# A change to a kernel

A Trainium2 kernel in Tile. Each change is traced through the code before it is run; then its result is given, and at the end why.

## The inputs

From the reference program:

~~~python
kernel_name = 'mk_cond_resid_d1_seqx_r2_26c2ff'
_drawn_inputs = setup_inputs
def setup_inputs(seed: int=0):
    np.random.seed(seed)
    _w = jnp.asarray
    def _rec_inputs():
        import jax
        import jax.numpy as jnp
        _rk = jax.random.key(seed)
        x = -0.000125 + 0.9999 * jax.random.normal(jax.random.fold_in(_rk, 1), (32, 512, 512), jnp.float32)
        _lenS = 512 - jax.random.randint(jax.random.fold_in(_rk, 7), (32,), 0, max(1, 512 // 4) + 1, jnp.int32)
        _lenS2 = 512 - jax.random.randint(jax.random.fold_in(_rk, 8), (32,), 0, max(1, 512 // 4) + 1, jnp.int32)
        cond_1024 = -0.00493535 + 1.00056 * jax.random.normal(jax.random.fold_in(_rk, 11), (32, 512), jnp.float32)
        return (x, cond_1024)
    x, cond_1024 = _rec_inputs()
    def _L0_cond_setup():
        import jax, jax.numpy as jnp
        import numpy as np
        import math
        N, T, D, H = (64, 256, 512, 512)
        def lstm_forward(x, h0, Wx, Wh, b):
            Hd = h0.shape[1]
            xW = jnp.einsum('ntd,dg->ntg', x, Wx) + b
            c0 = jnp.zeros_like(h0)
            def step(carry, xw_t):
                prev_h, prev_c = carry
                a = xw_t + prev_h @ Wh
                i = jax.nn.sigmoid(a[:, :Hd])
                f = jax.nn.sigmoid(a[:, Hd:2 * Hd])
                o = jax.nn.sigmoid(a[:, 2 * Hd:3 * Hd])
                g = jnp.tanh(a[:, 3 * Hd:])
                next_c = f * prev_c + i * g
                next_h = o * jnp.tanh(next_c)
                return ((next_h, next_c), next_h)
            (_, _), hs = jax.lax.scan(step, (h0, c0), jnp.swapaxes(xW, 0, 1))
            return jnp.swapaxes(hs, 0, 1)
        key = jax.random.key(seed)
        k1, k2, k3, k4 = jax.random.split(key, 4)
        x = jax.random.normal(k1, (N, T, D), dtype=jnp.float32)
        h0 = jax.random.normal(k2, (N, H), dtype=jnp.float32)
        Wx = jax.random.normal(k3, (D, 4 * H), dtype=jnp.float32) / math.sqrt(D)
        Wh = jax.random.normal(k4, (H, 4 * H), dtype=jnp.float32) / math.sqrt(H)
        b = jnp.zeros((4 * H,), dtype=jnp.float32)
        return {'x': x, 'h0': h0, 'Wx': Wx, 'Wh': Wh, 'b': b}
    _L0_cond_all = _L0_cond_setup()
    _L0_cond_in = {k: v for k, v in _L0_cond_all.items() if k in ('Wx', 'Wh', 'b')}
    del _L0_cond_all
    return {'x': x, 'cond_1024': cond_1024, 'L0_cond_Wx': _L0_cond_in['Wx'], 'L0_cond_Wh': _L0_cond_in['Wh'], 'L0_cond_b': _L0_cond_in['b']}
def setup_inputs(seed=0):
    import zlib
    import numpy as np
    out = dict(_drawn_inputs(seed))
    spreads = {'L0_cond_b': (0.0, 0.1)}
    factors = {}
    for name, (base, spread) in spreads.items():
        noise = np.random.default_rng([zlib.crc32(name.encode()), seed]).standard_normal(out[name].shape)
        drawn = base * np.exp(spread * noise) if base else spread * noise
        out[name] = jnp.asarray(drawn.astype(out[name].dtype))
    for name, factor in factors.items():
        out[name] = (out[name] * factor).astype(out[name].dtype)
    return out
~~~

## The kernel

This version passes the check below. Parts that the changes do not touch are left out, as marked.

~~~python
from bisect import insort
from contextlib import ExitStack
from itertools import count as count_from
import concourse.bass as bass
import concourse.tile as tile
from concourse import mybir
from concourse._compat import with_exitstack
F32 = mybir.dt.float32
AF = mybir.ActivationFunctionType
PSUM = bass.MemoryType.PSUM
DRAM = bass.MemoryType.DRAM
P = 128
B = 32
T = 512
NJ = 4
G = 4
IFG = 3 * P
ROW = 8
NROWS = T // ROW
C = 256
MO = 4
A_OPS = [('add', 2, 3), ('add', 1, 8), ('add', 0, 9), ('add', 6, 7), ('sub', 11, 0), ('sub', 6, 4), ('sub', 13, 2), ('sub', 12, 1), ('add', 1, 3), ('add', 13, 16), ('add', 5, 8), ('add', 3, 5), ('add', 4, 18), ('sub', 6, 0), ('sub', 4, 11), ('add', 5, 22), ('add', 19, 21), ('sub', 7, 19)]
A_OF = [0, 8, 0, 1, 9, 10, 11, 1, 12, 14, 15, 17, 16, 5, 13, 18, 2, 19, 20, 4, 21, 22, 23, 24, 25, 7]
B_OF = [[(2, 1), (3, 1)], [(6, 1)], [(3, 1), (0, -1)], [(4, 1), (6, 1)], [(0, 1), (6, 1)], [(0, 1)], [(1, 1), (3, 1)], [(4, 1), (7, -1)], [(1, 1), (3, 1), (4, 1), (6, 1), (5, -1), (7, -1)], [(3, 1), (0, -1)], [(4, 1), (6, 1), (5, -1), (7, -1)], [(0, 1), (7, -1)], [(4, 1), (0, -1)], [(5, 1)], [(3, 1), (7, -1)], [(1, 1), (6, 1), (2, -1)], [(2, 1), (6, -1)], [(1, 1), (6, 1), (2, -1), (5, -1)], [(2, 1), (1, -1)], [(1, 1)], [(0, 1), (2, 1), (5, 1), (7, 1), (1, -1), (3, -1), (4, -1), (6, -1)], [(1, 1), (3, 1), (7, -1)], [(7, 1)], [(1, 1), (4, 1), (6, 1), (2, -1), (5, -1), (7, -1)], [(4, 1), (7, -1)], [(5, 1), (7, 1), (1, -1), (3, -1)]]
C_OPS = [('sub', 4, 1), ('sub', 26, 3), ('sub', 26, 5), ('sub', 2, 28), ('sub', 3, 28), ('sub', 0, 29), ('sub', 29, 7), ('sub', 6, 32), ('add', 3, 32), ('sub', 33, 8), ('add', 8, 0), ('sub', 9, 27), ('add', 35, 10), ('sub', 11, 7), ('add', 37, 39), ('add', 27, 12), ('add', 39, 12), ('sub', 14, 40), ('sub', 13, 15), ('sub', 1, 15), ('sub', 16, 44), ('add', 1, 16), ('sub', 46, 17), ('sub', 45, 18), ('add', 13, 19), ('sub', 19, 49), ('sub', 20, 2), ('sub', 52, 42), ('sub', 21, 19), ('add', 6, 54), ('add', 14, 55), ('add', 14, 54), ('add', 53, 22), ('add', 55, 22), ('sub', 23, 17), ('add', 56, 60), ('add', 58, 61), ('add', 24, 61), ('add', 52, 63), ('sub', 63, 36), ('sub', 25, 57), ('sub', 25, 65)]
C_OF = [30, 38, 31, 34, 41, 48, 47, 43, 62, 50, 51, 59, 64, 66, 67, 56]
R = len(A_OF)
PAIR_A_OPS = [('add', 0, 1), ('add', 2, 3), ('add', 0, 3), ('sub', 1, 3), ('sub', 2, 0), ('sub', 5, 0), ('sub', 1, 9)]
PAIR_A_OF = [4, 5, 0, 1, 0, 3, 6, 7, 8, 8, 9, 3, 5, 10]
PAIR_B = [22, 5, 19, 13, 14, 12, 11, 24, 2, 16, 26, 17, 18, 1]
PAIR_C_OPS = [('add', 2, 3), ('add', 0, 4), ('add', 1, 4), ('add', 1, 5), ('add', 0, 5), ('add', 18, 6), ('sub', 16, 6), ('add', 19, 7), ('add', 20, 8), ('add', 2, 10), ('add', 23, 9), ('sub', 24, 11), ('add', 23, 12), ('add', 24, 12), ('add', 26, 13)]
PAIR_C_OF = [21, 14, 28, 15, 17, 25, 27, 22]
B_OF.append([(1, 1), (6, 1), (2, -1)])
PER = ROW * MO
HEAD = 6 * ROW
TAIL = 2 * ROW
NSB = (T - HEAD - TAIL) // PER
END = HEAD + NSB * PER
assert END + TAIL == T
LEAD = 25
NODES = 10
FIXED = 160
ROOM = 4300
FIRST_SUMS = 1200
BETWEEN = 1300
HEAD_ROOM = 5000
FILL_ROOM = 3000
HALF_ROOM = 2000
SPACING = 5
LATE_ORDER = (1, 0, 2, 3, (0, (0, 1)), (0, (2, 3)))
COPIED = (23, 24, 25)
SLACK = [2, 2, 2, 8]
PAIR_SLACK = [2, 6]
AHEAD = 5
RAW_FIRST = 4
def rows_by_use():
    found = []
    def visit(v):
        if v < 2 * MO:
            found.append(v // 2)
        else:
            visit(A_OPS[v - 2 * MO][1])
            visit(A_OPS[v - 2 * MO][2])
    for v in A_OF:
        visit(v)
    return list(dict.fromkeys(found))
ROWS_AT = rows_by_use()
PAIR_ROW = 2
UNITS = (
# ... lines 70 to 74 left out
EARLY = 2
RESIDENT = (0, 1, 5)
B_AT = [B_OF.index(b) for b in B_OF]
B_OPS = [
# ... lines 79 to 119 left out
def check_sums():
    value = {b: {b: 1} for b in range(8)}
    for op in B_OPS:
        if isinstance(op, int):
            continue
        n, how, a, b = op
        total = dict(value[a])
        for block, sign in value[b].items():
            total[block] = total.get(block, 0) + (sign if how == "add" else -sign)
        value[8 + n] = {block: sign for block, sign in total.items() if sign}
    for n, terms in enumerate(B_OF):
        assert len(terms) == 1 or value[8 + B_AT[n]] == dict(terms)
check_sums()
PAIR_AT = len(UNITS)
PAIRS = len(PAIR_A_OF)
SECOND_AT = PAIR_AT + PAIRS
OFF = 16
START_STEP = HEAD - LEAD
START = START_STEP + OFF
UNIT_AT = list(range(len(UNITS)))
def second_begin(n):
    return n + n * (START - SECOND_AT - PAIRS) // PAIRS
def begin(n):
    half, at = divmod(n, R // 2)
    return PER // 2 * half + at + (at >= 5) + (at >= 9)
def streamed(n):
    return len(B_OF[n]) > 1 or B_OF[n][0][0] not in RESIDENT
LAST = START + PER * (NSB - 1) + begin(R - 1)
HALVES = LAST + 3 - OFF
LOAD_AT = (2, 14, 15)
WH_AT = {k: 2 + k for k in range(NJ)}
KEPT_AT = (11, 4, 12)
XW_AT = 11
MADE_AHEAD, ON_POOL = 3, 5
MAKES_AT = {2: (1, 2), 9: (0, 1), 10: (2, PAIRS - RAW_FIRST - 1)}
LATE_ROW = END // ROW
LATE_END = END + ROW + 4
LATE_AT = [LAST + 2 + SPACING * u for u in range(NJ + 2)]
LATE_PLAN = (
# ... lines 159 to 164 left out
FILL_FROM, FILL_TO = LAST + 4, T - 3 + OFF
# ... lines 166 to 171 left out
        for _, a, b in a_ops:
# ... lines 173 to 175 left out
        for _, a, b in c_ops:
# ... lines 177 to 180 left out
        for i, (_, a, b) in enumerate(c_ops):
# ... lines 182 to 197 left out
        def done_at(n):
            return begin(n) + 4
# ... lines 200 to 208 left out
class Run:
    def __init__(self, scheme, at, row):
        self.scheme, self.at, self.row = scheme, at, row
CYCLE = Scheme(
    MO, A_OPS, A_OF, list(range(R)), C_OPS, C_OF, begin, lambda n: n % (R // 2) in (4, 8, 12), COPIED, SLACK
)
FIRST_PAIR, SECOND_PAIR = (
# ... lines 216 to 218 left out
RUNS = [Run(FIRST_PAIR, PAIR_AT, PAIR_ROW), Run(SECOND_PAIR, SECOND_AT, PAIR_ROW + 2)] + [
    Run(CYCLE, START + PER * sb, HEAD // ROW + MO * sb) for sb in range(NSB)
]
AT_FIRST = ((4, (4,)), (3, (2, 3)), (2, (7,)), (0, (1,)), (1, (6,)), (0, (5,)))
IN_STEPS = ((4, (4,)), (2, (7,)), (0, (1,)), (1, (6,)), (0, (5,)), (1, (5,)), (3, (2, 3)))
# ... lines 224 to 235 left out
):
    nc = tc.nc
    const = ctx.enter_context(tc.tile_pool(name="const", bufs=1))
    xpool = ctx.enter_context(tc.tile_pool(name="xpool", bufs=7))
    spool = ctx.enter_context(tc.tile_pool(name="spool", bufs=4))
    rpool = ctx.enter_context(tc.tile_pool(name="rpool", bufs=1))
    upool = ctx.enter_context(tc.tile_pool(name="upool", bufs=1))
    opool = ctx.enter_context(tc.tile_pool(name="opool", bufs=2))
    work = ctx.enter_context(tc.tile_pool(name="work", bufs=1))
    dram = ctx.enter_context(tc.tile_pool(name="dram", bufs=1, space=DRAM))
    psum = ctx.enter_context(tc.tile_pool(name="psum", bufs=1, space=PSUM))
    gates = [psum.tile([P, G * P], F32, name=f"gates_{i}") for i in range(2)]
    accs = [psum.tile([P, 2, C], F32, name=f"acc_{i}") for i in range(2)]
    p5 = psum.tile([P, 2, C], F32, name="p5")
    pps = [psum.tile([P, 2, C], F32, name=f"pp_{i}") for i in range(3)]
    bias_t = const.tile([P, G * NJ], F32, name="bias_t")
    bias_sb = const.tile([P, G * P], F32, name="bias_sb")
    h_init = const.tile([P, NJ, B], F32, name="h_init")
    wh_sb = const.tile([P, NJ, NJ, 2 * C], F32, name="wh_sb")
    raw_sb = const.tile([P, 8, 4, C], F32, name="raw_sb")
    raw = [raw_sb[:, i] for i in range(8)]
    tt_sb = const.tile([P, 8, 4, C], F32, name="tt_sb")
    tt_ = [tt_sb[:, i] for i in range(8)]
    rows, xw, stored = {}, {}, {}
    def load_row(i, a=0, b=ROW, queue=nc.sync):
        if i not in rows:
            rows[i] = xpool.tile([P, ROW, NJ, B], F32, name=f"row_{i}", tag="row")
        queue.dma_start(
            out=rows[i][:, a:b].rearrange("p t q b -> p (t q b)"),
            in_=x[i][:, a * P : b * P],
        )
    xr = {}
    def load_residual(t):
        m = xr[t] = xr[t + 1] = opool.tile([P, 2, NJ, B], F32, name=f"xr_{t}", tag="xr")
        i, a = divmod(t, ROW)
        nc.sync.dma_start(
            out=m.rearrange("p t q b -> p (t q b)"),
            in_=x[i][:, a * P : (a + 2) * P],
        )
    load_row(0, 0, 4, nc.scalar)
    load_row(0, 4, 8, nc.scalar)
    c_init = work.tile([P, P], F32, name="c_init", tag="c", bufs=2)
# ... lines 278 to 290 left out
    def load_wh(k):
        nc.sync.dma_start(out=wh_sb[:, k].rearrange("p j c -> p (j c)"), in_=wh[:, k])
    def t_pair(j):
        w, t = raw_sb[:, j::NJ], tt_sb[:, j::NJ]
        return [
            lambda: nc.vector.tensor_sub(t[:, :, 0::3], w[:, :, 1::2], w[:, :, 0:2]),
            lambda: nc.vector.tensor_sub(t[:, :, 1], w[:, :, 3], t[:, :, 0]),
            lambda: nc.vector.tensor_sub(t[:, :, 2], w[:, :, 2], t[:, :, 1]),
        ]
    def t_sums(i):
        w, t = raw[i], tt_[i]
        return [
            lambda: nc.vector.tensor_sub(t[:, 0::3], w[:, 1::2], w[:, 0:2]),
            lambda: nc.vector.tensor_sub(t[:, 1], w[:, 3], t[:, 0]),
            lambda: nc.vector.tensor_sub(t[:, 2], w[:, 2], t[:, 1]),
        ]
    def raw_factor(i, s):
        return raw[i][:, {1: 0, 2: 2, 3: 3}[s]] if s in (1, 2, 3) else tt_[i][:, {4: 2, 5: 0, 6: 1, 7: 3}[s]]
    PLACE = {1: (0, 0), 5: (0, 1), 6: (0, 2), 4: (1, 0), 7: (1, 1), 2: (1, 2), 3: (1, 3)}
    kept = {
        n: (
            dram.tile([P, 3 * C], F32, name=f"keep_a_{n}"),
            dram.tile([P, 4 * C], F32, name=f"keep_b_{n}"),
# ... lines 314 to 317 left out
    def keep(n, parts):
        a, b = kept[n]
        if len(parts) == 2:
            nc.sync.dma_start(out=a, in_=parts[0].rearrange("p n c -> p (n c)"))
            nc.sync.dma_start(out=b, in_=parts[1].rearrange("p n c -> p (n c)"))
            return
        a, b = (t.rearrange("p (n c) -> p n c", c=C) for t in kept[n])
        for to, part in zip((a[:, 0:1], a[:, 1:3], b[:, 0:2], b[:, 2:4]), parts):
            nc.sync.dma_start(out=to, in_=part)
    def parts_of(i):
        return raw[i][:, 0:1], tt_[i][:, 0:2], tt_[i][:, 2:4], raw[i][:, 2:4]
    def ring(n, name):
        return (
            rpool.tile([P, 3, C], F32, name=f"wa_{name}", tag="wa", bufs=3),
            rpool.tile([P, 4, C], F32, name=f"wb_{name}", tag="wb", bufs=4),
        )
    def views(t):
        a, b = t
        return (a[:, 0:1], a[:, 1:3]) + ((b[:, 0:2], b[:, 2:4]) if b is not None else ())
    def sources(u):
        return parts_of(u) if isinstance(u, int) else views(u)
    def combine(engine, to, how, a, b, parts):
        for part in parts:
            fn = engine.tensor_add if how == "add" else engine.tensor_sub
            fn(sources(to)[part], sources(a)[part], sources(b)[part])
    state = {}
    A_PART, B_PART, WHOLE = (0, 1), (2, 3), (0, 1, 2, 3)
    scratch = []
    def scratch_tile(i):
        return xpool.tile([P, ROW, NJ, B], F32, name=f"scratch_{i}", tag="row").rearrange("p t q b -> p (t q b)")
    def scratch_set(a, b):
        return a.rearrange("p (n c) -> p n c", c=C)[:, 0:3], b.rearrange("p (n c) -> p n c", c=C)
    late, stored_sums, waiting = [], set(), []
    def keep_now(n, t):
        keep(n, sources(t) if isinstance(t, int) else t)
        stored_sums.update((n, half) for half in range(2))
    def make_now(engine, t, how, a, b, n=None):
        combine(engine, t, how, a, b, WHOLE)
        if n is not None:
            keep_now(n, t)
    def make_soon(at, t, how, a, b, n):
        push(
            at + 2,
            7 * C + 3 * FIXED,
            lambda: make_now(nc.vector, t, how, a, b, n),
            lambda _: state["window"] >= at,
        )
    pair_factors = {}
    def make_for_pair(m, n, how, a, b):
        job = jobs[PAIR_AT + RAW_FIRST + m]
        assert n == B_AT[PAIR_B[RAW_FIRST + m]]
        def go():
            job.ring = pair_factors[n] = [rpool.tile([P, 3, C], F32, name=f"wa_make_{n}", tag="wa", bufs=3), None]
            combine(nc.gpsimd if m < ON_POOL else nc.vector, job.ring, how, a(), b(), A_PART)
            waiting.append((0 if m >= MADE_AHEAD else KEPT_AT[m], n, job.ring, 0))
        def rest():
            job.ring[1] = rpool.tile([P, 4, C], F32, name=f"wb_make_{n}", tag="wb", bufs=4)
            combine(nc.gpsimd, job.ring, how, a(), b(), B_PART)
            waiting.append((0 if m >= MADE_AHEAD else KEPT_AT[m], n, job.ring, 1))
        if m < MADE_AHEAD:
            go()
            rest()
        elif m < ON_POOL:
            job.first, job.rest = go, rest
        else:
            job.rest = rest
            push(
                job.w - 0.5,
                3 * C + FIXED,
                go,
                lambda _: state["window"] >= job.w - 1 and len(pair_factors) == m,
            )
    def one(u):
        return lambda: u
    def made_for(n):
        return lambda: pair_factors[n]
    PAIR_MAKES = (
        (14, "sub", one(3), one(7)),
        (12, "sub", one(4), one(0)),
        (11, "sub", one(0), one(7)),
        (7, "sub", one(4), one(7)),
        (2, "sub", one(3), one(0)),
        (16, "sub", one(2), one(6)),
        (15, "sub", one(1), made_for(16)),
        (17, "sub", made_for(15), one(5)),
        (18, "sub", one(2), one(1)),
    )
    def head(v):
        for entry in [entry for entry in waiting if entry[0] <= v]:
            waiting.remove(entry)
            _, n, t, half = entry
            nc.sync.dma_start(out=kept[n][half], in_=t[half].rearrange("p n c -> p (n c)"))
            stored_sums.add((n, half))
        pool = nc.gpsimd
        state["window"] = v
        if v == 2:
            rows[PAIR_ROW + 2] = xpool.tile([P, ROW, NJ, B], F32, name=f"row_{PAIR_ROW + 2}", tag="row")
            unit_free.append(rows[PAIR_ROW + 2].rearrange("p (h t) q b -> p h (t q b)", h=2))
            scratch.extend(ring(None, name) for name in ("early_0", "early_1"))
        if v == 4:
            tiles = [scratch_tile(i) for i in range(2)]
            extra.append(tiles[0].rearrange("p (h c) -> p h c", h=2))
            late.append(tiles[1])
            scratch.append(scratch_set(tiles[1], tiles[0]))
            make_now(pool, scratch[2], "add", 4, 6)
            make_now(pool, scratch[1], "sub", scratch[2], 5)
            make_soon(4, scratch[0], "add", 1, 3, 6)
            make_soon(6, scratch[2], "sub", scratch[0], 7, 21)
            make_soon(7, scratch[0], "add", scratch[0], scratch[1], 8)
            make_soon(8, scratch[2], "sub", 5, scratch[2], 25)
        if v == 5:
            keep_now(3, scratch[2])
            make_now(pool, scratch[1], "sub", scratch[1], 7)
        if v == 6:
            keep_now(10, scratch[1])
        if v == 9:
            make_now(pool, scratch[1], "sub", scratch[1], 2)
            make_now(pool, scratch[1], "add", scratch[1], 1)
        if v == 10:
            keep_now(23, scratch[1])
        if v in MAKES_AT:
            lo, hi = MAKES_AT[v]
            for m in range(lo, hi):
                make_for_pair(m, *PAIR_MAKES[m])
        if v == PAIR_AT + 4:
            pair_free.extend(
                spool.tile([P, 2, 2 * C], F32, name=f"slot_h{i}", tag="sums", bufs=2) for i in range(2)
            )
        if v == PAIR_AT + 5:
            pair_free.extend(t for t in unit_free if any(t is u for u in spare + pair_slots))
            pair_free.append(extra[0])
        if v == SECOND_AT - 2:
            scratch[:] = [scratch_set(late[0], scratch_tile(2))]
            make_now(pool, scratch[0], "add", 0, 6, 4)
        if v == SECOND_AT:
            make_now(pool, scratch[0], "add", 2, 3, 0)
        if v == SECOND_AT + 2:
            for t, k in zip(scratch[0], kept[23]):
                nc.sync.dma_start(out=t.rearrange("p n c -> p (n c)"), in_=k)
        if v == SECOND_AT + 3:
            make_now(pool, scratch[0], "sub", 0, scratch[0])
        if v == SECOND_AT + 1:
            keep_now(22, 7)
        if v == SECOND_AT + 2:
            keep_now(1, 6)
        if v == SECOND_AT + 4:
            make_now(pool, scratch[0], "sub", scratch[0], 3, 20)
            free.extend(as_slot(t[4]) for t in (raw, tt_))
        if v == SECOND_AT + 5:
            free.extend(as_slot(t[7]) for t in (raw, tt_))
        if v == SECOND_AT + 6:
            free.extend(as_slot(t[i]) for i in (2, 3, 6) for t in (raw, tt_))
        if v == SECOND_AT + 8:
            assert len(pair_free) == 6
            pair_free[:] = [t for t in pair_free if t is not extra[0]]
            for t in pair_free:
                if any(t is u for u in pair_slots):
                    node_free.extend(pair[:, e] for pair, u in zip(node_pairs[3:], pair_slots) if u is t for e in range(2))
                else:
                    free.append(t)
            pair_free.clear()
    def inner_sums(a, s):
        v = nc.vector
        return [s[:, g] for g in range(4)], [
            lambda: v.tensor_add(s[:, 0], a(1, 0), a(1, 1)),
            lambda: v.tensor_sub(s[:, 1], s[:, 0], a(0, 0)),
            lambda: v.tensor_sub(s[:, 2], a(0, 0), a(1, 0)),
            lambda: v.tensor_sub(s[:, 3], a(0, 1), s[:, 1]),
        ]
    def block(src):
        return lambda g, e: src[:, 4 * g : 4 * g + 4, e]
    def raw_block(i, k):
        return rows[i][:, :, 2 * k : 2 * k + 2]
    due, order = [], count_from(0)
    def push(window, columns, fn, ready):
        insort(due, (window, next(order), columns, fn, ready))
    def run_due(v, room):
# ... lines 495 to 507 left out
    node_pairs = [const.tile([P, 2, ROW, 2, B], F32, name=f"nodes_{i}") for i in range(NODES // 2)]
    node_free = [pair[:, e] for pair in node_pairs[:3] for e in range(2)]
    def node(sb, v):
        if v < 2 * sb.scheme.mo:
            return raw_block(sb.row + v // 2, v % 2)
        return nodes[sb, v]
    def node_done(sb, v):
        if v < 2 * sb.scheme.mo:
            return
        node_uses[sb, v] -= 1
        if node_uses[sb, v] == 0:
            node_free.append(nodes.pop((sb, v)))
    def push_sums(job, sb, n):
        mo, a_ops, a_of = sb.scheme.mo, sb.scheme.a_ops, sb.scheme.a_of
        def want(v):
# ... lines 523 to 527 left out
            node_uses[sb, v] = sb.scheme.node_uses[v]
            def make():
                dst = nodes[sb, v] = node_free.pop(0)
                fn = nc.vector.tensor_add if how == "add" else nc.vector.tensor_sub
                fn(dst, node(sb, a), node(sb, b))
                node_done(sb, a)
                node_done(sb, b)
# ... lines 535 to 542 left out
        def push_sum(i, fn):
            def go():
                s[i] = spool.tile([P, 4, B], F32, name=f"s{i}_{sb.at}_{n}", tag=f"s{i}", bufs=(4, 6, 4, 4)[i])
                fn(nc.vector, block(node(sb, a_of[n])))
            push(
                job.w + i,
                P,
                go,
                lambda v: v + 1 >= job.w + i
                and (a_of[n] < 2 * mo or (sb, a_of[n]) in nodes)
                and (i % 2 == 0 or s[i // 2] is not None),
            )
# ... lines 555 to 558 left out
    def left(a, s, sums):
        if s in (1, 2, 4):
            return a(*{1: (0, 0), 2: (0, 1), 4: (1, 1)}[s])
        return sums[{5: 0, 6: 1, 7: 2, 3: 3}[s]]
    jobs = {}
    count = 0
    def new_job(w, late5=False):
        nonlocal count
        job = Job()
        job.w, job.w5 = w, w + late5
        job.acc = accs[w % 2][:, w // 2 % 2]
        job.pp = pps[2 * count % 3], pps[(2 * count + 1) % 3]
        count += 1
        jobs[w] = job
        return job
    def product(job, s, part=None):
        early = job.w < EARLY
        first = gates[job.w].rearrange("p (n c) -> p n c", c=C) if early else job.pp[0]
# ... lines 577 to 598 left out
        for late, ss in AT_FIRST if v < OFF else IN_STEPS:
# ... lines 600 to 607 left out
        for late, parts in enumerate(LATE_PLAN):
# ... lines 609 to 615 left out
        job = jobs.get(v - 1)
        if job and job.w >= EARLY:
            copy_first(job)
        for job in (jobs.get(v - 1), jobs.get(v - 2)):
# ... lines 620 to 625 left out
    def evacuate_at_first(v):
        finish_halves(v)
        second_sum(v)
        third_sum(v)
        job = jobs.get(v - 1)
        if job and job.w >= EARLY:
            copy_first(job)
            copy_fifth(job)
    def finish_halves(v):
        taken = 0
        for half, late in ((1, 5), (0, 4)):
            job = jobs.get(v - late)
            if job:
                taken += job.finish(half)
        return taken
    def second_sum(v):
        job = jobs.get(v - 2)
        if not job or job.w < EARLY:
            return 0
        nc.vector.tensor_add(job.pu[:, 1], job.acc, job.p5)
        return C + FIXED
    def third_sum(v):
        job = jobs.get(v - 3)
        if not job:
            return 0
        if job.w >= EARLY:
            nc.scalar.copy(job.pp[0], job.pu)
        nc.scalar.copy(job.pp[1][:, 0], job.acc)
        nc.vector.tensor_add(job.pp[1][:, 1], job.acc, job.p5)
        return C + FIXED
    def copy_first(job):
        job.pu = upool.tile([P, 2, C], F32, name=f"pu_{job.w}", tag="pu", bufs=4)
        nc.scalar.copy(job.pu[:, 0], job.acc)
    def copy_fifth(job):
        job.p5 = upool.tile([P, C], F32, name=f"p5_{job.w}", tag="p5", bufs=4)
        nc.scalar.copy(job.p5, p5[:, job.w if job.w < EARLY else 0])
    spare = [const.tile([P, 2, 2 * C], F32, name="slot")]
    free = []
# ... lines 664 to 666 left out
    for run in RUNS:
        run.pool = pair_free if run.scheme is FIRST_PAIR else free
    def as_slot(t):
        return t.rearrange("p (h n) c -> p h (n c)", h=2)
    def store(i, j, f):
        if i not in stored:
            stored[i] = dram.tile([ROW, P, 2 * C], F32, name=f"xw_{i}", tag="xw", bufs=8)
        to = stored[i].rearrange("(g t) p c -> t p g c", g=2)
        for t in range(4):
            nc.sync.dma_start(out=to[t, j * B : (j + 1) * B], in_=f[t * B : (t + 1) * B])
    def store_half(i, h, js, f):
        if i not in stored:
            stored[i] = dram.tile([ROW, P, 2 * C], F32, name=f"xw_{i}", tag="xw", bufs=8)
        to = stored[i].rearrange("(u g t) p c -> u t p g c", u=2, g=2)
        for at, j in enumerate(js):
            for t in range(2):
                lo = (2 * at + t) * B
                nc.sync.dma_start(out=to[h, t, j * B : (j + 1) * B], in_=f[lo : lo + B])
    def half_block(src, h):
        return lambda g, e: src[:, 4 * h + 2 * g : 4 * h + 2 * g + 2, e]
    def half_factors(i, h, js, made):
        return lambda s: [
            (left(half_block(raw_block(i, k), h), s, made[k]), [raw_factor(NJ * k + j, s) for j in js])
            for k in range(2)
        ]
    def finish_unit(job, i, j, pool=unit_free):
        def finish(half):
            if half == 0:
                job.f = pool.pop(0)
# ... lines 696 to 709 left out
    def last_use(sb, v):
        c = sb.scheme
        return [u for u in (c.c_ops[v - c.r][1:] if v >= c.r else ()) if left_uses.get((sb, u)) == 1 and u not in c.c_of]
    def slot(sb, v):
        ends = last_use(sb, v)
        if ends:
            sums[sb, v] = sums[sb, ends[0]]
            moved.add((sb, ends[0]))
        else:
            sums[sb, v] = sb.pool.pop(0)
        left_uses[sb, v] = sb.scheme.uses[v]
    def used(sb, v):
        if (sb, v) in left_uses:
            left_uses[sb, v] -= 1
            if left_uses[sb, v] == 0:
                f = sums.pop((sb, v))
                if (sb, v) not in moved:
                    sb.pool.append(f)
    def put_out(sb, v):
        for at, u in enumerate(sb.scheme.c_of):
            if u == v:
                i, j = divmod(at, NJ)
                store(sb.row + i, j, sums[sb, v])
                used(sb, v)
    def add(c, v):
        return nc.vector.tensor_add if c.c_ops[v - c.r][0] == "add" else nc.vector.tensor_sub
    def finish_late(job, i, j):
        finish = finish_unit(job, i, j, free)
        def both(half):
            return finish(0) + finish(1) if half else 0
        return both
    def finish_product(job, sb, n):
        c = sb.scheme
        def finish(half):
            pp = job.pp[half].rearrange("p n c -> p (n c)")
            if n in c.copied:
# ... lines 746 to 748 left out
            def source(v):
                return pp if v == n else sums[sb, v][:, half]
# ... lines 751 to 764 left out
            for v in c.by_ready[n]:
                if v in c.at_half:
                    put_out(sb, v)
                    continue
                def go(v=v):
                    _, a, b = c.c_ops[v - c.r]
                    slot(sb, v)
                    add(c, v)(sums[sb, v], sums[sb, a], sums[sb, b])
                    used(sb, a)
                    used(sb, b)
                    put_out(sb, v)
# ... lines 776 to 784 left out
    def flat(bank):
        return bank if len(bank.shape) == 2 else bank.rearrange("p n c -> p (n c)")
    def direct(t, bank, qs=range(4), cols=slice(0, 2 * C)):
        i, a = divmod(t, ROW)
        for q in qs:
# ... lines 790 to 799 left out
    def keep_direct(t, bank, room):
        xw[t] = room
        nc.vector.tensor_add(xw[t], flat(bank), bias_sb)
# ... lines 803 to 806 left out
    def tail_room():
        if not node_free:
            f = free.pop(0)
            node_free.extend(f[:, e].rearrange("p (t e b) -> p t e b", t=ROW, e=2) for e in range(2))
        return node_free.pop(0).rearrange("p t e b -> p (t e b)")
# ... lines 812 to 825 left out
    def fill_bias(t):
        xw[t] = upool.tile([P, G * P], F32, name=f"xw_{t}", tag="xw", bufs=4)
        nc.scalar.copy(xw[t], bias_sb)
    def load_xw(t):
        i, a = divmod(t, ROW)
        nc.gpsimd.dma_start(out=xw[t], in_=stored[i][a], accum_op=mybir.AluOpType.add)
    halves = gates[HALVES % 2], gates[(HALVES + 1) % 2]
    HP = P // 2
    def half(a, m):
        return a.rearrange("p (g u) -> p g u", u=P)[:, :, m * HP : (m + 1) * HP]
    def bank_half(m):
        return halves[m][:, 0 : G * HP].rearrange("p (g u) -> p g u", u=HP)
    def seed_half(t, m):
        if t < T:
            nc.scalar.copy(bank_half(m), half(xw[t], m))
    def seed_first(t):
        if t == HALVES:
            seed_half(t, 0)
        elif t < HALVES:
            nc.scalar.copy(gates[t % 2][:, 0:IFG], xw[t][:, 0:IFG])
    def seed_last(t):
        if t == HALVES:
            seed_half(t, 1)
        elif t < HALVES:
            nc.scalar.copy(gates[(t + 1) % 2][:, IFG:], xw[t][:, IFG:])
    state.update(c=c_init, ht=h_init)
    ig = work.tile([P, P], F32, name="ig")
    def h_part(t):
        for g, cols in ((gates[t % 2], slice(0, IFG)), (gates[(t + 1) % 2], slice(IFG, G * P))):
            for k in range(NJ):
                for j in range(NJ):
                    nc.tensor.matmul(
                        g[j * B : (j + 1) * B, cols],
                        state["ht"][:, k, :],
                        wh_sb[:, k, j, cols],
                        start=False,
                        stop=True,
                        skip_group_check=True,
                    )
# ... lines 865 to 877 left out
    def x_last():
        state["x"] = work.tile([P, P], F32, name="x_last")
        nc.vector.transpose(state["x"], xr[T - 1][:, 1].rearrange("p q b -> p (q b)"))
    def cell(t):
        n, tt = divmod(t, ROW)
        s = work.tile([P, G, P], F32, name=f"s_{t}", tag="s")
        fc = work.tile([P, P], F32, name=f"fc_{t}", tag="fc")
        c = work.tile([P, P], F32, name=f"c_{t}", tag="c", bufs=2)
        tc_t, h = ig, fc
        ht = work.tile([P, NJ, B], F32, name=f"ht_{t}", tag="ht", bufs=3)
# ... lines 888 to 900 left out
    def cell_halves(t):
        n, tt = divmod(t, ROW)
        s = work.tile([P, G, P], F32, name=f"s_{t}", tag="s")
        fc = work.tile([P, P], F32, name=f"fc_{t}", tag="fc")
        c = work.tile([P, P], F32, name=f"c_{t}", tag="c", bufs=2)
        ht = work.tile([P, NJ, B], F32, name=f"ht_{t}", tag="ht", bufs=3) if t < T - 1 else None
        us = [slice(m * HP, (m + 1) * HP) for m in range(2)]
        def gates_of(m):
            g, u = bank_half(m), us[m]
            nc.scalar.activation(s[:, 0:2, u], g[:, 0:2], AF.Sigmoid)
            nc.scalar.activation(s[:, 2, u], g[:, 2], AF.Tanh)
            nc.scalar.activation(s[:, 3, u], g[:, 3], AF.Sigmoid)
        def sums_of(m):
            u = us[m]
            nc.vector.tensor_mul(fc[:, u], s[:, 1, u], state["c"][:, u])
            nc.vector.tensor_mul(ig[:, u], s[:, 0, u], s[:, 2, u])
            nc.vector.tensor_add(c[:, u], fc[:, u], ig[:, u])
        def end_of(m):
            u = us[m]
            nc.vector.tensor_mul(fc[:, u], s[:, 3, u], ig[:, u])
            if t == T - 1:
                nc.vector.tensor_add(ig[:, u], fc[:, u], state["x"][:, u])
            else:
                nc.vector.transpose(ht[:, 2 * m : 2 * m + 2].rearrange("p q b -> p (q b)"), fc[:, u])
# ... lines 925 to 944 left out
    def put_step(t):
        n, tt = divmod(t, ROW)
        ht = state["ht"]
        if tt % 2 == 0:
            state["oc"] = opool.tile([P, 2, NJ, B], F32, name=f"oc_{t}", tag="oc")
        (nc.gpsimd if t < T - 3 else nc.vector).tensor_add(state["oc"][:, tt % 2], xr[t][:, tt % 2], ht)
        if tt % 2 == 1 or t == T - 2:
            m = tt % 2 + 1
            nc.sync.dma_start(
                out=out[n][:, (tt + 1 - m) * P : (tt + 1) * P],
                in_=state["oc"][:, 0:m].rearrange("p t q b -> p (t q b)"),
            )
    for u, (i, j) in zip(UNIT_AT, UNITS):
        job = new_job(u)
        job.kind = (i, j)
# ... lines 960 to 964 left out
        job = new_job(w, True)
        job.kind = (None, j)
        job.acc, job.pp = jobs[LATE_AT[0]].acc, jobs[LATE_AT[0]].pp
    head_sums = {}
    def prepare(v):
        job = jobs.get(v)
        ops = []
        if job is None or job.w >= PAIR_AT:
            return ops
        i, j = job.kind
        x = lambda g, e: rows[i][:, 4 * g : 4 * g + 4, e::2]
        if i not in head_sums:
            both = spool.tile([P, 4, 4, 2, B], F32, name=f"s_h{i}", tag="sums", bufs=2)
            head_sums[i], ops = inner_sums(x, both)
        job.factors = lambda s: [
            (left(x, s, head_sums[i])[:, :, k], raw_factor(NJ * k + j, s)) for k in range(2)
        ]
        job.finish = finish_unit(job, i, j)
        job.release = lambda: None
        return ops
    later = [w for w in sorted(jobs) if w >= PAIR_AT]
    def announce(v):
        while later and later[0] <= v + AHEAD:
            job = jobs[later.pop(0)]
            describe(job, *job.kind)
    def describe_half(job, h, js):
        row = LATE_ROW + 1
        if not late_half:
            def begin():
                f = free.pop(0).rearrange("p k (g t b) -> p k g t b", g=8, t=2)
                for k in range(2):
                    made, more = inner_sums(half_block(raw_block(row, k), h), f[:, k, 0:4])
                    late_half.append(made)
                    half_ops.extend(more)
                half_ops.pop(0)()
# ... lines 1000 to 1006 left out
        job.factors = lambda s: half_factors(row, h, js, late_half)(s)
        job.finish = finish_late(job, row, (h, js))
    late_half, half_ops = [], []
    def describe_late(job, j):
        def make(i):
            def begin():
                if not late_pairs:
                    assert len(node_free) == NODES
                    node_free.clear()
                    late_pairs.extend(node_pairs)
                tt_[i] = late_pairs.pop(0).rearrange("p m t e b -> p (m t e b)").rearrange("p (n c) -> p n c", c=C)
                ops.extend(t_sums(i))
                ops.pop(0)()
            ops = []
            late_made[i] = []
            for m, columns in enumerate((2 * C, C, C)):
                def go(m=m):
                    (begin if m == 0 else ops.pop(0))()
                    late_made[i].append(m)
                push(
                    job.w - 2 + 0.75 * m,
                    columns,
                    go,
                    lambda v, m=m: v >= LAST + 4 and len(late_made[i]) == m,
                )
# ... lines 1032 to 1038 left out
            def both():
                f = free.pop(0).rearrange("p k (g t b) -> p k g t b", g=4, t=4)
                for k in range(2):
                    head_sums[LATE_ROW, k], more = inner_sums(block(raw_block(LATE_ROW, k)), f[:, k])
                    late_ops.extend(more)
                late_ops.pop(0)()
# ... lines 1045 to 1051 left out
        job.factors = lambda s: [
            (left(block(raw_block(LATE_ROW, k)), s, head_sums[LATE_ROW, k]), raw_factor(NJ * k + j, s)) for k in range(2)
        ]
        job.finish = finish_late(job, LATE_ROW, j)
    late_ops, late_made, late_pairs = [], {}, []
    def describe(job, sb, n):
        if sb is None:
            describe_late(job, n)
            return
        factor = B_AT[sb.scheme.b_of[n]]
        job.factor, job.kept = factor, kept.get(factor)
        if sb.scheme is FIRST_PAIR or sb.scheme is SECOND_PAIR and n == 0:
            job.kept = None
        if job.kept is None and n >= RAW_FIRST and sb.scheme is FIRST_PAIR and n < PAIRS - 1:
            right = lambda s: job.ring[PLACE[s][0]][:, PLACE[s][1]]
        elif job.kept is None:
            right = lambda s: raw_factor(B_OF[factor][0][0], s)
        else:
            right = lambda s: job.ring[PLACE[s][0]][:, PLACE[s][1]]
        left_of = sb.scheme.a_of[n]
        job.factors = lambda q: [(left(block(node(sb, left_of)), q, job.sums), right(q))]
        job.finish = finish_product(job, sb, n)
        job.release = lambda: node_done(sb, left_of)
        push_sums(job, sb, n)
    again = [i for i in range(8) if i not in RESIDENT][1::2]
    def fetch(v):
        job = jobs.get(v + 2)
        if job and LATE_AT[0] > job.w >= PAIR_AT and job.kept:
            assert {(job.factor, 0), (job.factor, 1)} <= stored_sums, (v, job.factor)
            job.ring = [rpool.tile([P, 3, C], F32, name=f"wa_{job.w}", tag="wa", bufs=3), None]
            nc.sync.dma_start(out=job.ring[0].rearrange("p n c -> p (n c)"), in_=job.kept[0])
        job = jobs.get(v)
        if job and LATE_AT[0] > job.w >= PAIR_AT and job.kept:
            job.ring[1] = rpool.tile([P, 4, C], F32, name=f"wb_{job.w}", tag="wb", bufs=4)
            nc.sync.dma_start(out=job.ring[1].rearrange("p n c -> p (n c)"), in_=job.kept[1])
        following = jobs.get(v + 1)
        if following and hasattr(following, "first"):
            following.first()
        if job and hasattr(job, "rest"):
            job.rest()
        if v in (LAST - 4, LAST - 2):
            load_row(END // ROW + (v - LAST + 4) // 2)
        for i in [i for i in range(8) if i not in RESIDENT][2 * (v - LAST) - 2 : 2 * (v - LAST)] if v > LAST else ():
            if i in again:
                f = free.pop(0)
                raw[i] = f.rearrange("p h (n c) -> p (h n) c", c=C)
            else:
                raw[i] = rpool.tile([P, 4, C], F32, name=f"raw_again_{i}", tag="wb", bufs=4)
            nc.sync.dma_start(out=raw[i].rearrange("p n c -> p (n c)"), in_=wx[i])
        sb, rest = divmod(v + 8 - START, PER)
        for k, at in WH_AT.items():
            if v == at:
                load_wh(k)
        if v in LOAD_AT:
            load_row(3 + LOAD_AT.index(v))
        if rest < MO and 0 <= sb < NSB:
            load_row(HEAD // ROW + MO * sb + ROWS_AT[rest])
    with tc.manual_schedule():
        warm = work.tile([P, G, P], F32, name="warm", tag="s")
# ... lines 1111 to 1122 left out
        first, second = jobs[0], jobs[1]
# ... lines 1124 to 1179 left out
        for k in range(T):
            if k % 2 == 0 and k + 2 < T:
                load_residual(k + 2)
            (h_part if k < HALVES else h_halves)(k)
            v = k + OFF
            if v < START:
                head(v)
            announce(v)
            for op in prepare(v):
                op()
            room = HEAD_ROOM if v < START - 4 else ROOM if k < HALVES - 1 else HALF_ROOM
            run_due(v, room - evacuate(v, room))
            products(v)
# ... lines 1193 to 1204 left out
_INS = ["x", "cond_1024", "L0_cond_Wx", "L0_cond_Wh", "L0_cond_b"]
# ... lines 1206 to 1221 left out
def kernel(**inputs):
# ... lines 1223 to 1228 left out
    arrays, args = {}, []
    for name in _INS:
        a = _laid_out(name, _np.asarray(inputs[name]))
        arrays[f"in_{name}_dram"] = a
        args.append(nc.dram_tensor(f"in_{name}_dram", a.shape, _mybir.dt.from_np(a.dtype), kind="ExternalInput").ap())
    args.append(nc.dram_tensor("out_0_dram", (NROWS, P, ROW * P), F32, kind="ExternalOutput").ap())
# ... lines 1235 to 1244 left out
~~~

## The check

Each version is built for the chip and then run in the instruction-level simulator with its race detector on. The run must end, and the outputs must be finite and agree with the reference within bounds. A version can fail by a data race, a semaphore race, a deadlock, NaN or inf, wrong values, a read of memory that it has not written, or a refusal by the build. The simulator fills memory that was never written with NaN and refuses most reads of bytes that still belong to an earlier tile. Tile gives a tile its slot at its first write; tiles of one tag take their slots in the order in which the code first writes them, while other ready work may be reordered; a deadlock over slots is found when the kernel is built.

## Change 1, to the kernel above

~~~diff
--- before.py
+++ after.py
@@ -148,10 +148,40 @@
 HALVES = LAST + 3 - OFF
 LOAD_AT = (2, 14, 15)
 WH_AT = {k: 2 + k for k in range(NJ)}
-KEPT_AT = (11, 4, 12)
+EARLY_SUMS = (
+    (12, 2, 5, None, "sub", 4, 0),
+    (18, 4, 6, 2, "sub", 2, 1),
+    (16, 4, 6.5, 0, "sub", 2, 6),
+    (15, 5, 7, 1, "sub", 1, 8),
+    (17, 6, 7.5, 2, "sub", 9, 5),
+    (2, 6, 8, 0, "sub", 3, 0),
+    (7, 7, 8.5, 1, "sub", 4, 7),
+    (14, 7, 9, None, "sub", 3, 7),
+    (11, 8, 9.5, None, "sub", 0, 7),
+)
+LATE_SUMS = (
+    (4, 16, 18, "add", 0, 6, True),
+    (0, 18, 20, "add", 2, 3, True),
+    (3, 20, 22, "add", 4, 6, True),
+    (10, 22, 24, "sub", 8, 5, False),
+    (10, 22, 25, "sub", 8, 7, True),
+    (23, 26, 28, "sub", 8, 2, False),
+    (23, 26, 29, "add", 8, 1, True),
+    (20, 30, 32, "sub", 0, 8, False),
+    (20, 30, 33, "sub", 8, 3, True),
+    (6, 34, 36, "add", 1, 3, True),
+    (21, 36, 38, "sub", 8, 7, True),
+    (25, 38, 40, "sub", 5, 8, True),
+    (8, 42, 43, "add", 8, 1, False),
+    (8, 42, 44, "add", 8, 3, True),
+)
+RELOADS = ((41, 10),)
+SINGLES = ((23, 22, 7), (24, 1, 6))
+RELEASES = ((26, 4), (28, 6), (35, 2), (42, 7), (46, 3))
+ROWS_IN = (0, 1, 2, 10)
+DIRECT = (14, 12, 11)
+EARLY_SINGLES = (1, 22)
 XW_AT = 11
-MADE_AHEAD, ON_POOL = 3, 5
-MAKES_AT = {2: (1, 2), 9: (0, 1), 10: (2, PAIRS - RAW_FIRST - 1)}
 LATE_ROW = END // ROW
 LATE_END = END + ROW + 4
 LATE_AT = [LAST + 2 + SPACING * u for u in range(NJ + 2)]
@@ -347,98 +377,55 @@
         return xpool.tile([P, ROW, NJ, B], F32, name=f"scratch_{i}", tag="row").rearrange("p t q b -> p (t q b)")
     def scratch_set(a, b):
         return a.rearrange("p (n c) -> p n c", c=C)[:, 0:3], b.rearrange("p (n c) -> p n c", c=C)
-    late, stored_sums, waiting = [], set(), []
+    late, stored_sums = [], set()
     def keep_now(n, t):
         keep(n, sources(t) if isinstance(t, int) else t)
         stored_sums.update((n, half) for half in range(2))
-    def make_now(engine, t, how, a, b, n=None):
-        combine(engine, t, how, a, b, WHOLE)
-        if n is not None:
-            keep_now(n, t)
-    def make_soon(at, t, how, a, b, n):
-        push(
-            at + 2,
-            7 * C + 3 * FIXED,
-            lambda: make_now(nc.vector, t, how, a, b, n),
-            lambda _: state["window"] >= at,
-        )
-    pair_factors = {}
-    def make_for_pair(m, n, how, a, b):
-        job = jobs[PAIR_AT + RAW_FIRST + m]
-        assert n == B_AT[PAIR_B[RAW_FIRST + m]]
-        def go():
-            job.ring = pair_factors[n] = [rpool.tile([P, 3, C], F32, name=f"wa_make_{n}", tag="wa", bufs=3), None]
-            combine(nc.gpsimd if m < ON_POOL else nc.vector, job.ring, how, a(), b(), A_PART)
-            waiting.append((0 if m >= MADE_AHEAD else KEPT_AT[m], n, job.ring, 0))
-        def rest():
-            job.ring[1] = rpool.tile([P, 4, C], F32, name=f"wb_make_{n}", tag="wb", bufs=4)
-            combine(nc.gpsimd, job.ring, how, a(), b(), B_PART)
-            waiting.append((0 if m >= MADE_AHEAD else KEPT_AT[m], n, job.ring, 1))
-        if m < MADE_AHEAD:
-            go()
-            rest()
-        elif m < ON_POOL:
-            job.first, job.rest = go, rest
-        else:
-            job.rest = rest
+    def make(n, at, by, to, how, a, b, keeps=True):
+        done = []
+        def part(k):
+            t = to()
+            combine(nc.vector, t, how, a() if callable(a) else a, b() if callable(b) else b, (k,))
+            done.append(k)
+            if keeps and k % 2:
+                half = k // 2
+                nc.sync.dma_start(out=kept[n][half], in_=t[half].rearrange("p n c -> p (n c)"))
+                stored_sums.add((n, half))
+        for k in range(4):
             push(
-                job.w - 0.5,
-                3 * C + FIXED,
-                go,
-                lambda _: state["window"] >= job.w - 1 and len(pair_factors) == m,
+                by + k / 8,
+                (1 if k == 0 else 2) * C,
+                lambda k=k: part(k),
+                lambda _, k=k: state["window"] >= at and len(done) == k,
             )
-    def one(u):
-        return lambda: u
-    def made_for(n):
-        return lambda: pair_factors[n]
-    PAIR_MAKES = (
-        (14, "sub", one(3), one(7)),
-        (12, "sub", one(4), one(0)),
-        (11, "sub", one(0), one(7)),
-        (7, "sub", one(4), one(7)),
-        (2, "sub", one(3), one(0)),
-        (16, "sub", one(2), one(6)),
-        (15, "sub", one(1), made_for(16)),
-        (17, "sub", made_for(15), one(5)),
-        (18, "sub", one(2), one(1)),
-    )
+    def in_ring(n):
+        job = jobs[PAIR_AT + PAIR_B.index(n)]
+        def to():
+            if not hasattr(job, "ring"):
+                job.ring = ring(None, f"make_{n}")
+            return job.ring
+        return to
+    S = [lambda i=i: scratch[i] for i in range(5)]
+    def reload(n, t):
+        for to, k in zip(t, kept[n]):
+            nc.sync.dma_start(out=to.rearrange("p n c -> p (n c)"), in_=k)
     def head(v):
-        for entry in [entry for entry in waiting if entry[0] <= v]:
-            waiting.remove(entry)
-            _, n, t, half = entry
-            nc.sync.dma_start(out=kept[n][half], in_=t[half].rearrange("p n c -> p (n c)"))
-            stored_sums.add((n, half))
-        pool = nc.gpsimd
         state["window"] = v
         if v == 2:
-            rows[PAIR_ROW + 2] = xpool.tile([P, ROW, NJ, B], F32, name=f"row_{PAIR_ROW + 2}", tag="row")
+            tiles = []
+            for i in range(2):
+                k = PAIR_ROW + 1 + i
+                rows[k] = xpool.tile([P, ROW, NJ, B], F32, name=f"row_{k}", tag="row")
+                tiles.append(scratch_tile(i))
             unit_free.append(rows[PAIR_ROW + 2].rearrange("p (h t) q b -> p h (t q b)", h=2))
             scratch.extend(ring(None, name) for name in ("early_0", "early_1"))
-        if v == 4:
-            tiles = [scratch_tile(i) for i in range(2)]
+            in_ring(12)()
             extra.append(tiles[0].rearrange("p (h c) -> p h c", h=2))
+            scratch.append(scratch_set(tiles[1], tiles[0]))
             late.append(tiles[1])
-            scratch.append(scratch_set(tiles[1], tiles[0]))
-            make_now(pool, scratch[2], "add", 4, 6)
-            make_now(pool, scratch[1], "sub", scratch[2], 5)
-            make_soon(4, scratch[0], "add", 1, 3, 6)
-            make_soon(6, scratch[2], "sub", scratch[0], 7, 21)
-            make_soon(7, scratch[0], "add", scratch[0], scratch[1], 8)
-            make_soon(8, scratch[2], "sub", 5, scratch[2], 25)
-        if v == 5:
-            keep_now(3, scratch[2])
-            make_now(pool, scratch[1], "sub", scratch[1], 7)
-        if v == 6:
-            keep_now(10, scratch[1])
-        if v == 9:
-            make_now(pool, scratch[1], "sub", scratch[1], 2)
-            make_now(pool, scratch[1], "add", scratch[1], 1)
-        if v == 10:
-            keep_now(23, scratch[1])
-        if v in MAKES_AT:
-            lo, hi = MAKES_AT[v]
-            for m in range(lo, hi):
-                make_for_pair(m, *PAIR_MAKES[m])
+            for args in EARLY_SUMS:
+                n, at, by, to, how, a, b = args
+                make(n, at, by, S[to] if isinstance(to, int) else in_ring(n), how, *(u if u < 8 else S[u - 8] for u in (a, b)))
         if v == PAIR_AT + 4:
             pair_free.extend(
                 spool.tile([P, 2, 2 * C], F32, name=f"slot_h{i}", tag="sums", bufs=2) for i in range(2)
@@ -446,27 +433,19 @@
         if v == PAIR_AT + 5:
             pair_free.extend(t for t in unit_free if any(t is u for u in spare + pair_slots))
             pair_free.append(extra[0])
-        if v == SECOND_AT - 2:
-            scratch[:] = [scratch_set(late[0], scratch_tile(2))]
-            make_now(pool, scratch[0], "add", 0, 6, 4)
-        if v == SECOND_AT:
-            make_now(pool, scratch[0], "add", 2, 3, 0)
-        if v == SECOND_AT + 2:
-            for t, k in zip(scratch[0], kept[23]):
-                nc.sync.dma_start(out=t.rearrange("p n c -> p (n c)"), in_=k)
-        if v == SECOND_AT + 3:
-            make_now(pool, scratch[0], "sub", 0, scratch[0])
-        if v == SECOND_AT + 1:
-            keep_now(22, 7)
-        if v == SECOND_AT + 2:
-            keep_now(1, 6)
-        if v == SECOND_AT + 4:
-            make_now(pool, scratch[0], "sub", scratch[0], 3, 20)
-            free.extend(as_slot(t[4]) for t in (raw, tt_))
-        if v == SECOND_AT + 5:
-            free.extend(as_slot(t[7]) for t in (raw, tt_))
-        if v == SECOND_AT + 6:
-            free.extend(as_slot(t[i]) for i in (2, 3, 6) for t in (raw, tt_))
+        if v == OFF:
+            scratch.append(scratch_set(late[0], scratch_tile(2)))
+            for n, at, by, how, a, b, keeps in LATE_SUMS:
+                make(n, at, by, S[3], how, *(u if u < 8 else S[u - 5] for u in (a, b)), keeps)
+        for at, n in RELOADS:
+            if v == at:
+                reload(n, scratch[3])
+        for at, n, i in SINGLES:
+            if v == at:
+                keep_now(n, i)
+        for at, i in RELEASES:
+            if v == at:
+                free.extend(as_slot(t[i]) for t in (raw, tt_))
         if v == SECOND_AT + 8:
             assert len(pair_free) == 6
             pair_free[:] = [t for t in pair_free if t is not extra[0]]
@@ -1060,9 +1039,10 @@
             return
         factor = B_AT[sb.scheme.b_of[n]]
         job.factor, job.kept = factor, kept.get(factor)
-        if sb.scheme is FIRST_PAIR or sb.scheme is SECOND_PAIR and n == 0:
+        direct = sb.scheme is FIRST_PAIR and factor in DIRECT
+        if direct or factor in EARLY_SINGLES and sb.scheme in (FIRST_PAIR, SECOND_PAIR) and job.w < SECOND_AT + 4:
             job.kept = None
-        if job.kept is None and n >= RAW_FIRST and sb.scheme is FIRST_PAIR and n < PAIRS - 1:
+        if direct:
             right = lambda s: job.ring[PLACE[s][0]][:, PLACE[s][1]]
         elif job.kept is None:
             right = lambda s: raw_factor(B_OF[factor][0][0], s)
@@ -1084,11 +1064,6 @@
         if job and LATE_AT[0] > job.w >= PAIR_AT and job.kept:
             job.ring[1] = rpool.tile([P, 4, C], F32, name=f"wb_{job.w}", tag="wb", bufs=4)
             nc.sync.dma_start(out=job.ring[1].rearrange("p n c -> p (n c)"), in_=job.kept[1])
-        following = jobs.get(v + 1)
-        if following and hasattr(following, "first"):
-            following.first()
-        if job and hasattr(job, "rest"):
-            job.rest()
         if v in (LAST - 4, LAST - 2):
             load_row(END // ROW + (v - LAST + 4) // 2)
         for i in [i for i in range(8) if i not in RESIDENT][2 * (v - LAST) - 2 : 2 * (v - LAST)] if v > LAST else ():
@@ -1104,8 +1079,8 @@
                 load_wh(k)
         if v in LOAD_AT:
             load_row(3 + LOAD_AT.index(v))
-        if rest < MO and 0 <= sb < NSB:
-            load_row(HEAD // ROW + MO * sb + ROWS_AT[rest])
+        if rest in ROWS_IN and 0 <= sb < NSB:
+            load_row(HEAD // ROW + MO * sb + ROWS_AT[ROWS_IN.index(rest)])
     with tc.manual_schedule():
         warm = work.tile([P, G, P], F32, name="warm", tag="s")
         nc.scalar.activation(warm[:, 0], c_init, AF.Sigmoid)
@@ -1182,7 +1157,7 @@
                 load_residual(k + 2)
             (h_part if k < HALVES else h_halves)(k)
             v = k + OFF
-            if v < START:
+            if v < START + 8:
                 head(v)
             announce(v)
             for op in prepare(v):
~~~

### Trace

**Step 1. The diff, in order.**
1. Constants: `KEPT_AT`, `MADE_AHEAD`, `ON_POOL`, `MAKES_AT` go. `EARLY_SUMS`, `LATE_SUMS`, `RELOADS`, `SINGLES`, `RELEASES`, `ROWS_IN`, `DIRECT`, `EARLY_SINGLES` come.
2. `make_now`, `make_soon`, `make_for_pair` and `waiting` are replaced by `make` (four parts, all on `nc.vector`), `in_ring`, `S`, `reload`. Tags `wa`, `wb`; DRAM `kept`.
3. `head`: rows 3 and 4, two scratch tiles and the rings are made at v=2; releases are spread to v=26..46.
4. `describe`: which jobs read `raw`, the ring or the stream.
5. `fetch`: `first`/`rest` calls go; the fourth row of a cycle is loaded at rest 10.
6. `head` runs for `v < START + 8`.

**Step 2. Constants.** `END` = 496, `START` = 39, `LAST` = 39+416+30 = 485. The list `UNITS` is left out; pairs begin at row 2, so rows 0 and 1 give 8 units, `PAIR_AT` = 8, `SECOND_AT` = 22. A second-pair job n sits at 22+n+3n//14, the last at 37.

**Step 3. Are the sums the right ones?** Against `B_OF`: 12 = 4−0, 18 = 2−1, 16 = 2−6, 15 = 1−(2−6), 17 = S1−5 with S1 holding 15, 2 = 3−0, 7 = 4−7, 14 = 3−7, 11 = 0−7. Late: 4 = 0+6, 0 = 2+3, 3 = 4+6, 10 = 3's sum −5−7, 23 = that −2+1, 20 = 0−(23)−3, 6 = 1+3, 21 = that −7, 25 = 5−(21), then 10 reloaded, +1 +3 = 8. All agree, signs included. With 1 and 22 in `SINGLES`, every streamed factor is stored; 9, 24 and 26 are aliases of 2, 7 and 15.

**Step 4. Index of the scratch sets.** Early uses `S[u - 8]`, so 8 and 9 are scratch 0 and 1. Late uses `S[u - 5]`, so 8 is scratch 3. The list has two rings, then one `scratch_set` at v=2, then one appended at v==16: index 3. `callable(a)` separates ints from lambdas. Views have the same part shapes as `parts_of`: 1, 2, 2, 2 blocks, which follows `PLACE`.

**Step 5. Can a chained sum overtake its source?** 16 has keys 6.5 to 6.875, 15 has 7 to 7.375, and 2, which overwrites S0, has 8 and up. The `at` values rise with the keys, and `insort` keeps the list by key. How `run_due` skips entries is left out. With entries taken in key order, the order holds; Tile adds the waits for the DMA reads of the old scratch data.

**Step 6. Ring slots.** `wa` has 3: first writes come as make_12 (5), early_0 (6.5), early_1 (7), then make_14 (9) and make_11 (9.5). The last use of early_0 is factor 2 (8) and its store; of early_1, factor 7 (8.5). Both precede in program order the writes that need their slots, so no wait points backward. At v=13 job 15 asks for `wa` while 12, 13 and 14 hold it; job 12's last `wa` read is s=6, one window late, thus in window 13, the same as in steady state. `wb` has 4: make_12, early_0, early_1, make_14, and make_11 takes a finished early slot. Job 15's comes at v=15 from the other early slot. No cycle here.

**Step 7. Row slots, 7.** After v=2: rows 0 to 4, s0, s1. Row 5 at v=15 and s2 at v≥16 take the slots of rows 0 and 1, whose units end by about window 11. At v=31, 32, 33 three rows are loaded: live are 4, 5, s1, s2, so rows 2, 3 and s0 supply three. The old fourth load at 34 would lack a sure slot, hence rest 10, v=41: row 4's last use is the node sum of n=13 (w=37), made before then. `ROWS_AT` is [0, 1, 3, 2]; relative row 2 first enters at n=9, w = 39+11 = 50, announced at 45. In time.

**Step 8. Is `rows[3]` made twice?** `head(2)` assigns `rows[k]` without a test, and `load_row(3)` runs at v=2. If `fetch(2)` came before `head(2)`, the loaded tile would be dropped. The calls for v<16 are left out. In the printed loop `head` opens the window, ahead of `products`; with that order `load_row` finds the key and fills it. No printed line shows the failing order.

**Step 9. The slot pool `free`, once released by v=28, now 2 at 26, 2 at 28.** Second-pair n=0 finishes half 0 at v=26. Products 0, 1, 2 need a held slot each at 26, 27, 28, and op 14 a fourth at 29. Supply: 2, 2, 4, 4. At 30 the `pair_free` remainder arrives, about 3. It fits without spare. The cycle's first half comes at 43, with 42's release already in. The final total matches the old one. Parts of `finish_product` are left out; the printed `slot` closes it so far.

**Step 10. Releases against readers.** Raw 4: last sum 3, keys to 22.375, released 26. Raw 6: job 21 (factor 1, read raw) ends at 25, store at 24, released 28. Raw 2: key 28.375, released 35. Raw 7: 38.375, released 42; job 22 ends at 26. Raw 3: key 44.375, released 46. Reuse is inside `raw_sb`/`tt_sb`, so Tile orders it when the program order is right.

**Step 11. The reload.** `(41, 10)` writes scratch 3 in `head(41)`, ahead of `run_due(41)`. Factor 25 reads and writes it with keys 40 to 40.375, ready from 38. Would part 3 run only at v=41? It has windows 38, 39 and 40 with `ROOM` 4300 less evacuation, against 7·256 columns. The room probably suffices; `run_due` is left out, so a residual doubt stays. Factor 10's stored copy is complete since key 25.375, and DRAM tile dependencies order the read.

**Step 12. `describe` and `fetch`.** `DIRECT` jobs 12, 13, 14 have `job.ring` before their products. Factors 22 and 1 in the first pair and 22 at w=22 read `raw`; second-pair factor 1 (w=37) streams, fetched at 35 after the store at 24. 5, 19, 13 have no `kept`, being resident. First streamed pair fetch: v=13 for 7, key at most 8.875. Cycle factor 8: fetched at 46, keys to 44.375. The asserts hold.

**Step 13. Raw data for early sums.** The old code read 4 and 0 at v=2, and 4, 6, 1, 3 at v=4, so all four pairs of `tt_` are begun by then; new reads start no earlier. All operands are SBUF on VectorE from partition 0; the Trainium skill asks two SBUF inputs to share a start quadrant, which they do. The Pool work removed takes no hand-placed wait with it.

**Step 14. Weighing.** Everything printed balances: slots, factors, deadlines and the extended `head`, needed since `state["window"]` must reach 42. The riskiest new access is the reload of scratch 3 at v=41, closed by the readiness of factor 25 from 38 and its keys near 40; second is the assignment of `rows[3]`. Neither has a printed line leading to failure. The forecast is a pass.

Verdict before the run: it passes the check (chance of passing: 77 in 100).

### Result

The version passed the check.

## Why change 1 passed

A near version deadlocked:

~~~text
DeadlockException: Deadlock detected!
Tile row_8_3153 (needed by I-3154, InstDMACopy from kernel.py::291) is waiting for a slot of tag 'row' of pool 'xpool' (bufs=7); all of that tag's slots are held by row_4_295, row_5_1169, row_6_2846, row_7_2953, row_9_3051, scratch_1_303, scratch_2_1208.
If the tiles on a line above must be live at the same time, raise bufs= for their tag or give some of them another tag.
  line 1205, in kernel: with _tile.TileContext(nc) as tc:
~~~

From that version to this one:

~~~diff
--- before.py
+++ after.py
@@ -179,4 +179,6 @@
 SINGLES = ((23, 22, 7), (24, 1, 6))
 RELEASES = ((26, 4), (28, 6), (35, 2), (42, 7), (46, 3))
+ROWS_IN = (0, 1, 2, 10)
+DIRECT = (14, 12, 11)
 EARLY_SINGLES = (1, 22)
 XW_AT = 11
@@ -411,10 +413,12 @@
         state["window"] = v
         if v == 2:
-            for i in (PAIR_ROW + 1, PAIR_ROW + 2):
-                rows[i] = xpool.tile([P, ROW, NJ, B], F32, name=f"row_{i}", tag="row")
+            tiles = []
+            for i in range(2):
+                k = PAIR_ROW + 1 + i
+                rows[k] = xpool.tile([P, ROW, NJ, B], F32, name=f"row_{k}", tag="row")
+                tiles.append(scratch_tile(i))
             unit_free.append(rows[PAIR_ROW + 2].rearrange("p (h t) q b -> p h (t q b)", h=2))
             scratch.extend(ring(None, name) for name in ("early_0", "early_1"))
             in_ring(12)()
-            tiles = [scratch_tile(i) for i in range(2)]
             extra.append(tiles[0].rearrange("p (h c) -> p h c", h=2))
             scratch.append(scratch_set(tiles[1], tiles[0]))
@@ -1036,7 +1040,8 @@
         factor = B_AT[sb.scheme.b_of[n]]
         job.factor, job.kept = factor, kept.get(factor)
-        if hasattr(job, "ring") or factor in EARLY_SINGLES and sb.scheme in (FIRST_PAIR, SECOND_PAIR) and job.w < SECOND_AT + 4:
+        direct = sb.scheme is FIRST_PAIR and factor in DIRECT
+        if direct or factor in EARLY_SINGLES and sb.scheme in (FIRST_PAIR, SECOND_PAIR) and job.w < SECOND_AT + 4:
             job.kept = None
-        if hasattr(job, "ring"):
+        if direct:
             right = lambda s: job.ring[PLACE[s][0]][:, PLACE[s][1]]
         elif job.kept is None:
@@ -1075,6 +1080,6 @@
         if v in LOAD_AT:
             load_row(3 + LOAD_AT.index(v))
-        if rest < MO and 0 <= sb < NSB:
-            load_row(HEAD // ROW + MO * sb + ROWS_AT[rest])
+        if rest in ROWS_IN and 0 <= sb < NSB:
+            load_row(HEAD // ROW + MO * sb + ROWS_AT[ROWS_IN.index(rest)])
     with tc.manual_schedule():
         warm = work.tile([P, G, P], F32, name="warm", tag="s")
~~~

The place that the message names is tag `row`, `bufs=7`. The change builds factor sums in `scratch[3]`, made of `late[0]` (scratch_1) and scratch_2, through `LATE_SUMS` until about window 44; the kernel before ended that use at `SECOND_AT + 4` = 26, so four loads at 31 to 34 found slots.

Now rows 4 and 5 plus the two scratch tiles hold four slots at 31, and three loads fill the rest. The near version kept `rest < MO`, so its fourth load, row_8, came at v=34. Its message lists exactly row_4, row_5, row_6, row_7, row_9, scratch_1 and scratch_2 as holders. Row 5 is still read for n=11 (w=35) and row 4 for n=13 (w=37). The message does not print the whole cycle; likely the waiting `nc.sync` copy blocks later ring fetches, residual loads and stores on that queue, which the work that would free a slot needs.

`ROWS_IN = (0, 1, 2, 10)` moves that load to v=41, after both rows' last reads, and still ahead of row_8's first use at w=50, announced at 45. The deciding rule, a slot taken at first write from seven, is in the message and the stated Tile behaviour.

On a chip. No chip run of this version is shown, and a pass in the simulator leaves that open.

The trace in hindsight. The forecast was right. Step 7 decided it: rows 4 and 5 with s1 and s2 live, three loads served, the fourth at 34 without a slot, rest 10 as the cure. Its `ROWS_AT` [0, 1, 3, 2] agrees with the message's row_6, row_7, row_9, row_8.

Step 13 claims more than the lines show in "4, 6, 1, 3 at v=4": the sum of 1 and 3 went through `make_soon(4, ...)`, key 6, ready from window 4, so it may have run later than v=4. The conclusion survives.

Left-out lines carried step 2 (`UNITS` giving 8), step 5 (`run_due`), step 9 ("about 3") and step 11's room. The pass settles, for the simulator, step 8's doubt over `rows[3]`, step 9's slots without spare and step 11's reload at 41.

To carry over. When scratch tiles sharing a tag with streamed rows are kept alive longer, count the tag's live tiles at each later load against `bufs`, and check that the load which would be one too many comes after the last read of a tile it can replace.
